# A change to a kernel

A Trainium2 kernel in raw Bass. Each change is traced through the code before it is run; then its result is given, and at the end why.

## The inputs

From the reference program:

~~~python
kernel_name = 'mk_vit_tower_postln_d4_tok_img256_r4_822c09'
~~~

The reference program's inputs, by name, type and shape:

~~~text
x: float32 [16, 3, 96, 96]
L0_tok_W: float32 [64, 768]
L0_tok_b: float32 [64]
L0_attn_ln_w: float32 [64]
L0_attn_ln_b: float32 [64]
L0_attn_Wu: float32 [64, 128]
L0_attn_bu: float32 [128]
L0_attn_Wv: float32 [64, 128]
L0_attn_bv: float32 [128]
L0_attn_Wbase: float32 [64, 128]
L0_attn_bbase: float32 [128]
L0_attn_q_w: float32 [1, 128]
L0_attn_q_b: float32 [1, 128]
L0_attn_k_w: float32 [1, 128]
L0_attn_k_b: float32 [1, 128]
L0_attn_w_rel: float32 [2047]
L0_attn_Wo: float32 [128, 64]
L0_attn_bo: float32 [64]
L0_ffn_gate_w: float32 [64, 8]
L0_ffn_gate_b: float32 [8]
L0_ffn_w1: float32 [8, 64, 256]
L0_ffn_b1: float32 [8, 256]
L0_ffn_w2: float32 [8, 256, 64]
L0_ffn_b2: float32 [8, 64]
L1_attn_nu_log: float32 [64]
L1_attn_theta_log: float32 [64]
L1_attn_gamma_log: float32 [64]
L1_attn_B_re: float32 [64, 64]
L1_attn_B_im: float32 [64, 64]
L1_attn_C_re: float32 [64, 64]
L1_attn_C_im: float32 [64, 64]
L1_ffn_router_w: float32 [8, 64]
L1_ffn_w1: float32 [8, 64, 64]
L1_ffn_b1: float32 [8, 64]
L1_ffn_w2: float32 [8, 64, 64]
L1_ffn_b2: float32 [8, 64]
L2_attn_Wq: float32 [64, 64]
L2_attn_Wk: float32 [64, 64]
L2_attn_Wv: float32 [64, 64]
L2_attn_Wo: float32 [64, 64]
L2_ffn_gamma: float32 [64]
L2_ffn_beta: float32 [64]
L2_ffn_Wr: float32 [64, 8]
L2_ffn_br: float32 [8]
L2_ffn_W1: float32 [8, 64, 128]
L2_ffn_b1: float32 [8, 128]
L2_ffn_W2: float32 [8, 128, 64]
L2_ffn_b2: float32 [8, 64]
L3_attn_W: float32 [64, 64]
L3_ffn_W1: float32 [64, 256]
L3_ffn_b1: float32 [256]
L3_ffn_Wg: float32 [256, 8]
L3_ffn_bg: float32 [8]
L3_ffn_Wd: float32 [8, 256, 64]
L3_ffn_bd: float32 [8, 64]
~~~

## The kernel

This version passes the check below. Parts that the changes do not touch are left out, as marked.

~~~python
from contextlib import ExitStack
import numpy as np
import concourse.bass as bass
from concourse import mybir
ALU = mybir.AluOpType
ACT = mybir.ActivationFunctionType
AX = mybir.AxisListType.X
F32 = mybir.dt.float32
BF16 = mybir.dt.bfloat16
I32 = mybir.dt.int32
P = 128
IMAGES, SIDE, PATCH, CHANNELS = 16, 96, 16, 3
POS = (SIDE // PATCH) ** 2
TOK = IMAGES * POS
D = 64
HALF = TOK // 2
TT, NT = 96, HALF // 96
PER = IMAGES // 2
IN_K = CHANNELS * PATCH * PATCH // P
E = 8
CAP = -(-5 * TOK // (4 * E))
MPE = 1024
HEADS, DH, TOP = 4, 16, 8
SPAD = 40
QT = 5
FT = 5
NEG = -1.0e30
EPS = 1e-5
FMAX = 3.4028234e38
PI = float(np.pi)
WIDTHS = [
# ... lines 32 to 45 left out
OFF = {}
_at = 0
for _name, _w in WIDTHS:
    OFF[_name] = (_at, _at + _w)
    _at += _w
WCOLS = _at
GROUPS = {"tok": ("tok_w", "gamma_log"), "a0": ("bu", "bo_row"), "f0": ("gate_w", "w1_0"), "f0b": ("w2_0", "w2_0"),
          "cen": ("lru_c1", "b2_2"), "r1": ("lru_b1", "w1_1"), "r2": ("wq2", "w1_2"), "r3": ("W3", "Wd")}
CONST_WIDTHS = [("ident", P), ("ident2", P), ("centre", P), ("mean", 2), ("rope_c", POS), ("rope_s", POS), ("sign", 1),
                ("first", E)]
COFF = {}
# ... lines 57 to 60 left out
CCOLS = _at
BCONST_WIDTHS = [("ones_tri", 2 * TT), ("ident", P), ("id2", D), ("selk", QT * P)]
BOFF = {}
# ... lines 64 to 67 left out
BCOLS = _at
SEL1, SEL2 = 2 * E * P, E * P
SEMS = """tok_w const bconst sels maskk patch0 patch1 patch2 patch3 patch4 patch5
# ... lines 71 to 79 left out
k_done q_done v2_done q_hi q_parts k_parts k_bounce k_bcast v2_ready score_mm score_red exp2_in exp2_out
prob2 prob2_t prob2_copied ctx2_done ctx2_ready
x3_done x3_ready s3_done h3_t h3_copied exp3_in exp3_out p3_ready p3_t p3_copied
h3_ready y3_done comb3_done wd_c bias3 bias3_c bias3_split hres hres_in tile3 ss
out_act out_dve stored""".split()
def tower(nc, patches, weights, consts, bconsts, sels, maskk, bias3, scratch, out):
    with ExitStack() as ctx:
        def sb(name, shape, dt=F32):
            return ctx.enter_context(nc.sbuf_tensor(name, shape, dt))
        S = {n: ctx.enter_context(nc.semaphore(n)) for n in SEMS}
        X = sb("patch_sb", [P, IN_K, TOK])
        WT = sb("weights_sb", [P, WCOLS])
        CT = sb("consts_sb", [P, CCOLS])
        BT = sb("bconsts_sb", [P, BCOLS], BF16)
        SL = sb("selectors", [P, SEL1 + SEL2], BF16)
        def w(name, rows=P, r0=0):
            a, b = OFF[name]
            return WT[r0:r0 + rows, a:b]
        def c(name, rows=P, r0=0):
            a, b = COFF[name]
            return CT[r0:r0 + rows, a:b]
        def cb(name, rows=P, r0=0):
            a, b = BOFF[name]
            return BT[r0:r0 + rows, a:b]
        HP = sb("h", [P, HALF])
        XN = sb("xn", [P, HALF])
        XC = sb("centred", [P, HALF])
        SQ = sb("squares", [P, HALF])
        SD = sb("std", [P, 4 * NT])
        WRG, BRC = sb("router2_gamma", [P, 2 * E]), sb("router2_bias", [TT, E])
        RS = sb("rstd", [TT, 4 * NT])
        eps = sb("eps", [P, 2])
        ones = sb("ones", [1, HALF])
        csum = sb("row_sums", [P, 32])
        U, B1, B2 = (sb(n, [P, TOK]) for n in ("u_sb", "base_sb", "base_sw_sb"))
        V = sb("v_sb", [P, 8, P])
        QP, QS, KP, KS = (sb(n, [P, TOK]) for n in ("qp", "qs", "kp", "ks"))
        QF, KF = sb("q_rot", [P, TOK]), sb("k_rot", [P, TOK])
        ST, KT = sb("s_biased", [P, 8, POS]), sb("kernel_T", [P, 8, POS])
        UC = sb("u_ctx", [P, TOK])
        lg = sb("logits_sb", [P, 2 * NT, E])
        ex = sb("exp_sb", [P, 2 * NT, E])
        t8 = [sb(f"gate_tmp{i}", [P, 2 * NT, E]) for i in range(4)]
# ... lines 123 to 127 left out
        CTF = sb("combine_parts_T32", [P, HALF])
        idle_in = sb("idle_operand", [P, 512], BF16)
        RING, GRING = 8, 4
        HR = sb("hidden", [P, RING, 2, HALF])
        HG = sb("hidden_gated", [P, GRING, 2, HALF])
        RY = sb("guard_y", [P, HALF])
# ... lines 134 to 143 left out
        WC, WS = sb("lru_wc", [P, TOK]), sb("lru_ws", [P, TOK])
        QA = sb("q_parts12", [P, QT * P], BF16)
        QB = sb("q_part3_sel", [P, QT * P], BF16)
        q2b = sb("q2_tmp", [D, QT * P], BF16)
        qres = sb("q_rest", [P, QT * P])
        KB = sb("k_parts_img", [P, POS * D], BF16)
        k1f = sb("k_rest", [TT, NT * P])
        kp3 = sb("k_parts_tok", [TT, 3, NT * P], BF16)
        SC = sb("scores", [P, QT, HEADS, SPAD])
        REP = sb("scores_rest", [P, QT, HEADS, SPAD])
        PR = sb("probs", [P, QT, HEADS, 64])
        top = sb("top8", [P, QT, HEADS, 8])
        d20 = [sb(f"row_stat{i}", [P, QT * HEADS]) for i in range(2)]
        PT = sb("probs_T", [P, 2, QT * P])
        VB = sb("v_blockdiag", [P, 2, IMAGES, 2 * DH])
        CX = sb("ctx2_sb", [P, HALF])
        XT = sb("x3_T", [P, HALF])
# ... lines 161 to 163 left out
        ET = sb("probs3_T", [POS, 8, P])
        HB = sb("h_by_image", [POS, PER, P])
        HH = HR[:, 0:2, :, :].rearrange("p c h n -> p c (h n)")
        BR = sb("bias3_rows", [65, E * D])
        BT3, BR3 = sb("bias3_bf", [65, E * D], BF16), sb("bias3_rest", [65, E * D])
        BD3 = sb("bias3_parts", [65, E * D], BF16)
        one3 = sb("ones_bf", [65, P], BF16)
        YM = X[:, :, :].rearrange("p k t -> p (k t)")[:, 0:FT * (E + 1) * D].rearrange("p (i d e) -> p i d e", e=E + 1, d=D)
        R = sb("residual", [P, FT, D])
        R2, ss = sb("residual_sq", [P, FT, D]), sb("square_sums", [P, FT])
        O = sb("out_sb", [P, FT, D])
        warm = sb("table_warm", [1, 32])
        PS = ctx.enter_context(nc.psum_tensor("ps", [P, 8, 512], F32))
        ZA, ZB, G, YB, MB = 0, 2, 4, 6, 7
        def two(bank, rows=P, r0=0):
            return PS[r0:r0 + rows, bank:bank + 2, 0:HALF]
        def flat2(bank, n, rows=P):
            return PS[0:rows, bank:bank + 2, :].rearrange("p b f -> p (b f)")[:, 0:n]
        def halves(ap):
            return ap.rearrange("p (h n) -> p h n", h=2)
        psY = PS[:, YB, 0:HALF]
# ... lines 185 to 190 left out
        def cols(t):
            return slice(t * TT, (t + 1) * TT)
        def rows(h):
            return slice(h * 64, h * 64 + 64)
        def img(b):
            return (b % 2) * 64, b // 2
        FFN = {0: (2 * E, lambda ch: ch // 2), 1: (E // 2, lambda ch: ch), 2: (E, lambda ch: ch)}
        BASE = {0: 0, 1: 2 * E, 2: 2 * E + E // 2}
        GBASE = {0: 0, 1: E, 2: E + E // 2}
        CHUNKS = 2 * E + E // 2 + E
# ... lines 201 to 203 left out
            def load(group, sem):
                a, b = OFF[GROUPS[group][0]][0], OFF[GROUPS[group][1]][1]
                sp.dma_start(WT[:, a:b], weights[:, a:b]).then_inc(S[sem], 16)
# ... lines 207 to 244 left out
        def _(pool):
            steps = [0]
            def link(ins):
                steps[0] += 1
                ins.then_inc(S["pool_step"], 1)
                pool.wait_ge(S["pool_step"], steps[0])
            def gates32(n):
                pool.wait_ge(S["comb_t"], n + 1)
                pool.tensor_copy(CTF[0:6 * E, :], CT3[0:6 * E, :]).then_inc(S["ctf_ready"], 1)
# ... lines 254 to 268 left out
            link(pool.memset(ck[:, 0:1], 1.0))
            link(pool.memset(sk[:, 0:1], 0.0))
            link(pool.memset(rr[:, 0:TOK:POS], 0.0))
            pool.wait_ge(S["bconst"], 16)
            pool.tensor_copy(KB[0:64, :].rearrange("p (s e) -> p s e", s=POS),
                             cb("id2", 64).unsqueeze(1).to_broadcast([64, POS, D])).then_inc(S["idrep"], 1)
            pool.wait_ge(S["idrep"], 1)
            pool.tensor_copy(QB[64:120, :], cb("selk", 56, 64)).then_inc(S["idrep"], 1)
            pool.wait_ge(S["idrep"], 2)
            gates32(0)
            pool.wait_ge(S["lru_sin"], 2)
            link(pool.tensor_scalar(rr[:, :], rr[:, :], par[:, 1:2], None, ALU.mult))
# ... lines 281 to 297 left out
            pool.tensor_scalar(Sin[:, :], sk[:, :], par[:, 3:4], c("sign"), ALU.mult, ALU.mult).then_inc(S["lru_tab"], 1)
            pool.tensor_scalar(Cout[:, :], ck[:, :], c("sign"), None, ALU.mult).then_inc(S["lru_tab"], 1)
            pool.tensor_scalar(Sout[:, :], sk[:, :], -1.0, None, ALU.mult).then_inc(S["lru_tab"], 1)
            gates32(1)
            pool.wait_ge(S["w_r2"], 16)
            pool.tensor_scalar(WRG[:, :], w("Wr"), w("gam2"), None, ALU.mult).then_inc(S["wr_gam"], 1)
            gates32(2)
            pool.wait_ge(S["bias3_c"], 1)
            link(pool.tensor_copy(BD3[0:1, :], BR[0:1, :]))
            for r in (32, 64):
# ... lines 308 to 310 left out
            link(pool.tensor_copy(BT3[64:65, :], BR3[64:65, :]))
            pool.tensor_tensor(BD3[64:65, :], BR3[64:65, :], BT3[64:65, :], ALU.subtract).then_inc(S["bias3_split"], 1)
        @block.tensor
        def _(pe):
            mm = pe.matmul
            def idle(n, bank):
                for _ in range(n):
                    mm(PS[:, bank, :], idle_in[:, 0:P], idle_in[:, :], start=True, stop=True)
            def variance(k):
                idle(2, ZA)
                pe.wait_ge(S["sq"], k + 1)
                for t in range(NT):
                    last = mm(psVar[:, 2 * t:2 * t + 2], SQ[:, cols(t)], c("mean"), start=True, stop=True)
                last.then_inc(S["var"], 1)
            def broadcast(dst, at):
                for t in range(NT):
                    for h in range(2):
                        last = mm(dst[rows(h), cols(t)], RS[:, at + 2 * t + h:at + 2 * t + h + 1].to_broadcast([TT, D]),
                                  c("ident", TT)[:, 0:TT], start=True, stop=True)
                last.then_inc(S["bc"], 1)
            def spread(k):
                idle(1 if k in (1, 3) else 3, ZA)
                pe.wait_ge(S["rs"], k + 1)
                broadcast(psBC, 0)
                idle(2, ZA)
            def residual(name, stop=False):
                mm(psY, c(name), HP[:, :], start=True, stop=stop, skip_group_check=True)
            def logits(n, src, weight):
                for t in range(NT):
                    last = mm(PS[0:TT, MB, 2 * E * t:2 * E * (t + 1)], src[:, cols(t)], weight, start=True, stop=True)
                last.then_inc(S["logits"], 1)
            def ffn(n, src):
# ... lines 343 to 346 left out
                def up(ch):
                    z = ZA if ch % 2 == 0 else ZB
                    if ch >= 2:
                        pe.wait_ge(S["act_out"], BASE[n] + ch - 1)
                    for h in range(2):
                        last = mm(PS[:, z + h, 0:HALF], w1[rows(h), ch, :], src[rows(h), :], start=True, stop=True)
                    last.then_inc(S["z_done"], 1)
                def gate(g, before):
                    for h in range(2):
                        if before > 0:
                            pe.wait_ge(S["gated"], 2 * (BASE[n] + before - 1) + h + 1)
                        mm(PS[:, G + h, 0:HALF], sel[:, g, h, :], CT3[:, :], start=True, stop=True)\
                            .then_inc(S["gates"], 1)
                def down(ch):
                    pe.wait_ge(S["gated"], 2 * (BASE[n] + ch) + 2)
                    for h in range(2):
                        last = mm(PS[rows(h), YB, 0:HALF], w2[:, ch, :], HG[:, ch % GRING, h, :],
                                  start=False, stop=(ch == chunks - 1), skip_group_check=True)
                    last.then_inc(S["y_done"], 1)
# ... lines 366 to 391 left out
                for ch in range(chunks):
# ... lines 393 to 397 left out
                    if n == 2 and ch == 2:
                        pe.wait_ge(S["hp"], 6)
                        mm(psY, c("ident"), HP[:, :], start=False, stop=False, skip_group_check=True)
                    if ch > 0:
                        down(ch - 1)
                    if early[1] + ch < chunks:
                        up(early[1] + ch)
                down(chunks - 1)
            pe.wait_ge(S["still"], 1)
            pe.wait_ge(S["filled"], 3)
            pe.wait_ge(S["tok_w"], 16)
            for j in range(2):
                mm(PS[:, ZB + j, :].rearrange("p (a e) -> p a e", a=4), ones[0:1, 0:P],
                   w("bv_row", 1).unsqueeze(1).to_broadcast([1, 4, P]), start=True, stop=False, skip_group_check=True)
            idle(2, ZA)
            pe.wait_ge(S["rows_c"], 2)
            mm(psY, w("tok_b_row", 1), ones[0:1, :], start=True, stop=False, skip_group_check=True)
            tokw = w("tok_w").rearrange("p (k d) -> p k d", k=IN_K)
            for k in range(IN_K):
                pe.wait_ge(S[f"patch{k}"], 16)
# ... lines 418 to 441 left out
            pe.wait_ge(S["silu_base"], 2)
            idle(8, G)
            pe.wait_ge(S["q_ready"], 1)
            idle(6, G)
            pe.wait_ge(S["k_ready"], 1)
            for b in range(IMAGES):
                r0, q = img(b)
                last = mm(PS[r0:r0 + POS, ZA, q * POS:(q + 1) * POS], KF[:, b * POS:(b + 1) * POS],
                          QF[:, b * POS:(b + 1) * POS], start=True, stop=True)
            last.then_inc(S["qk_done"], 1)
            idle(4, G)
            pe.wait_ge(S["kern_ready"], 1)
            pe.wait_ge(S["silu_v"], 1)
            for b in range(IMAGES):
                r0, q = img(b)
                last = mm(PS[:, ZB + b % 2, q * POS:(q + 1) * POS], V[r0:r0 + POS, q, :],
                          KT[r0:r0 + POS, q, :], start=True, stop=True)
            last.then_inc(S["ctx_done"], 1)
            pe.wait_ge(S["silu_u"], 1)
            pe.wait_ge(S["wo_c"], 1)
            pe.wait_ge(S["hp"], 1)
            residual("ident")
            mm(psY, w("bo_row", 1), ones[0:1, :], start=False, stop=False, skip_group_check=True)
            idle(3, MB)
            pe.wait_ge(S["uc_ready"], 1)
            for h in range(2):
                last = mm(PS[rows(h), YB, 0:HALF], w("Wo"), UC[:, h * HALF:(h + 1) * HALF],
# ... lines 469 to 475 left out
            pe.wait_ge(S["w_f0b"], 16)
            pe.wait_ge(S["hp"], 2)
            ffn(0, HP)
            idle(2, ZA)
# ... lines 480 to 631 left out
            def n3(q):
                return 64 if q == 0 else P
            def tok3(q, ch):
                return HH[:, ch, 4 * P:TOK] if q == 0 else HH[:, ch, (q - 1) * P:q * P]
            def y3(q):
                return PS[0:n3(q), 4 if q == 0 else q - 1, :]
            for h in range(2):
                mm(PS[32 * h:32 * h + 32, YB, 0:D], HP[:, 2 * P:HALF], c("ident")[:, rows(h)], start=True, stop=True)
            for q in range(1, FT):
                last = mm(PS[:, YB, q * D:(q + 1) * D], HP[:, ((q - 1) % 2) * P:((q - 1) % 2 + 1) * P],
                          c("ident")[:, rows((q - 1) // 2)], start=True, stop=True)
            last.then_inc(S["hres"], 1)
            pe.wait_ge(S["bias3_split"], 1)
            wd = w("Wd").rearrange("p (c f) -> p c f", c=2)
            def bias(q):
                mm(y3(q), one3[:, 0:n3(q)], BD3[:, :], start=True, stop=False, skip_group_check=True)
            def part(q, ch):
                return mm(y3(q), tok3(q, ch), wd[:, ch, :], start=False, stop=(ch == 1), skip_group_check=True)
            def logit(q, ch):
                return mm(PS[0:n3(q), MB, q * E:(q + 1) * E], tok3(q, ch), w("Wg")[:, ch * E:(ch + 1) * E],
                          start=False, stop=(ch == 1), skip_group_check=True)
            bias(0)
            mm(PS[:, MB, 0:FT * E], idle_in[:, 0:P], idle_in[:, 0:FT * E], start=True, stop=False, skip_group_check=True)
            pe.wait_ge(S["wd_c"], 2)
            pe.wait_ge(S["h3_ready"], 2)
            logit(0, 0)
            part(0, 0)
            for q in range(1, FT):
                logit(q, 0)
            bias(1)
            bias(2)
            pe.wait_ge(S["h3_ready"], 4)
            for q in range(FT):
                last = logit(q, 1)
            last.then_inc(S["logits"], 1)
            part(0, 1).then_inc(S["y3_done"], 1)
            bias(3)
            bias(4)
            for q in range(1, FT):
                part(q, 0)
                part(q, 1).then_inc(S["y3_done"], 1)
        @block.scalar
        def _(act):
            steps = [0]
            def link(ins):
                steps[0] += 1
                ins.then_inc(S["act_step"], 1)
                act.wait_ge(S["act_step"], steps[0])
            def square(k, sem, count):
                act.wait_ge(S[sem], count)
                act.activation(SQ[:, :], psY, ACT.Square).then_inc(S["sq"], 1)
                act.wait_ge(S["var"], k + 1)
                if k == 5:
                    act.activation(SD[0:TT, 2 * NT:4 * NT], psVar, ACT.Sqrt, bias=eps[0:TT, 1:2], scale=1.0 + EPS)\
                       .then_inc(S["sd"], 1)
                act.activation(SD[0:TT, 0:2 * NT], psVar, ACT.Sqrt, bias=eps[0:TT, 0:1]).then_inc(S["sd"], 1)
            tables = [0]
            def table(func):
                tables[0] += 1
                act.activation(warm[:, tables[0]:tables[0] + 1], warm[:, 0:1], func)
            def hidden(n, func, chunk):
                for ch in chunk:
                    at = BASE[n] + ch
                    act.wait_ge(S["z_done"], at + 1)
                    if at >= RING:
                        act.wait_ge(S["gated"], 2 * (at - RING) + 2)
                    act.activation(HR[:, at % RING, :, :], two(ZA if ch % 2 == 0 else ZB), func,
                                   bias=w(f"b1_{n}")[:, ch:ch + 1]).then_inc(S["act_out"], 1)
# ... lines 700 to 774 left out
            act.wait_ge(S["exp3_in"], 1)
            act.activation(E3[:, :, :], S3[:, :, :], ACT.Exp, scale=float(D) ** -0.5).then_inc(S["exp3_out"], 1)
            table(ACT.Sqrt)
            act.wait_ge(S["p3_t"], 1)
# ... lines 779 to 781 left out
            table(ACT.Gelu)
            act.wait_ge(S["w_r3"], 16)
            for ch in range(2):
                act.wait_ge(S["z_done"], CHUNKS + ch + 1)
                for dst, a, b in ((HH[:, ch, 0:4 * P], 0, 2 * P), (HH[:, ch, 4 * P:TOK], 2 * P, HALF)):
                    act.activation(halves(dst), two(ZA if ch == 0 else ZB)[:, :, a:b], ACT.Gelu,
                                   bias=w("b1_3")[:, ch:ch + 1]).then_inc(S["h3_ready"], 1)
            table(ACT.Exp)
            act.wait_ge(S["hres"], 1)
            act.activation(YM[0:64, 0, :, E], PS[0:64, YB, 0:D], ACT.Copy).then_inc(S["hres_in"], 1)
            act.activation(YM[:, 1:FT, :, E], PS[:, YB, D:FT * D].rearrange("p (q d) -> p q d", d=D), ACT.Copy)\
               .then_inc(S["hres_in"], 1)
            act.wait_ge(S["exp_in"], 4)
            act.activation(ex[:, 0:FT, :], t8[0][:, 0:FT, :], ACT.Exp).then_inc(S["exp_out"], 1)
            table(ACT.Sqrt)
            def squares3(q):
                p = 64 if q == 0 else P
                act.wait_ge(S["tile3"], q + 1)
                act.activation(R2[0:p, q, :], R[0:p, q, :], ACT.Square, accum_out=ss[0:p, q:q + 1]).then_inc(S["ss"], 1)
            def root3(a, b):
                act.wait_ge(S["ss"], b)
                act.activation(SD[:, a:b], ss[:, a:b], ACT.Sqrt, bias=eps[:, 0:1], scale=1.0 / D).then_inc(S["sd"], 1)
            def out3(q):
                p = 64 if q == 0 else P
                act.activation(O[0:p, q, :], R[0:p, q, :], ACT.Copy, scale=m6[5][0:p, q:q + 1]).then_inc(S["out_act"], 1)
            for q in range(3):
                squares3(q)
# ... lines 809 to 818 left out
        def _(dve):
            steps = [0]
            def step(ins):
                steps[0] += 1
                ins.then_inc(S["dve_step"], 1)
            def sync():
                dve.wait_ge(S["dve_step"], steps[0])
            def link(ins):
                step(ins)
                sync()
            def centre_rows(a, parts, groups, sem):
                x = WT[0:parts, a:a + groups * D].rearrange("p (g d) -> p g d", d=D)
                link(dve.tensor_reduce(csum[0:parts, 0:groups], x, AX, ALU.add))
                sums = csum[0:parts, 0:groups].unsqueeze(2).to_broadcast([parts, groups, D])
                dve.scalar_tensor_tensor(x, sums, -1.0 / D, x, ALU.mult, ALU.add).then_inc(S[sem], 1)
            def variance(k):
                dve.wait_ge(S["sq"], k + 1)
                dve.tensor_copy(XC[:, :], psY).then_inc(S["xc"], 1)
                dve.wait_ge(S["sd"], k + 1 if k < 5 else k + 2)
                n = 4 * NT if k == 5 else 2 * NT
                dve.reciprocal(RS[:, 0:n], SD[0:TT, 0:n]).then_inc(S["rs"], 1)
            def normalise(k, dst, sem):
                dve.wait_ge(S["bc"], k + 1 if k < 5 else k + 2)
                dve.tensor_tensor(dst, XC[:, :], psBC, ALU.mult).then_inc(S[sem], 1)
            def col(x, p, n):
                return x[0:p, 0:n].unsqueeze(2).to_broadcast([p, n, E])
            def t_(x, p, n):
                return x[0:p, 0:n, :]
            def top_first(dst, score, best, tmp, mxi, p, n):
                link(dve.tensor_tensor(t_(tmp, p, n), t_(score, p, n), col(best, p, n), ALU.is_equal))
                link(dve.tensor_tensor(t_(tmp, p, n), t_(tmp, p, n),
                                       c("first", p).unsqueeze(1).to_broadcast([p, n, E]), ALU.mult))
                link(dve.tensor_reduce(mxi[0:p, 0:n], t_(tmp, p, n), AX, ALU.max))
                link(dve.tensor_tensor(t_(dst, p, n), t_(tmp, p, n), col(mxi, p, n), ALU.is_equal))
            def split_gates(n):
                link(dve.tensor_copy(comb3[:, :, 0:E], comb[0:TT, :, :]))
                link(dve.tensor_tensor(t8[1][0:TT, :, :], comb[0:TT, :, :], comb3[:, :, 0:E], ALU.subtract))
                link(dve.tensor_copy(comb3[:, :, E:2 * E], t8[1][0:TT, :, :]))
                dve.tensor_tensor(comb3[:, :, 2 * E:3 * E], t8[1][0:TT, :, :], comb3[:, :, E:2 * E],
                                  ALU.subtract).then_inc(S["comb_split"], 1)
                if n == 2:
                    normalise(5, HP[:, :], "hp")
                dve.wait_ge(S["comb_turned"], n + 1)
                dve.tensor_copy(CT3[0:6 * E, :], psCT).then_inc(S["comb_t"], 1)
# ... lines 863 to 868 left out
                dve.tensor_tensor(m6[1][0:p, :], m6[4][0:p, :], m6[0][0:p, :], ALU.subtract).then_inc(S["exp_in"], 1)
# ... lines 870 to 877 left out
            def gate_hidden(n):
                chunks, gate_of = FFN[n]
                for ch in range(chunks):
                    at = BASE[n] + ch
                    dve.wait_ge(S["act_out"], at + 1)
                    if at >= GRING:
                        dve.wait_ge(S["y_done"], at - GRING + 1)
                    for h in range(2):
                        dve.wait_ge(S["gates"], 2 * (GBASE[n] + gate_of(ch)) + h + 1)
                        dve.tensor_tensor(HG[:, at % GRING, h, :], HR[:, at % RING, h, :], PS[:, G + h, 0:HALF], ALU.mult)\
                           .then_inc(S["gated"], 1)
# ... lines 889 to 902 left out
            normalise(0, QF[:, 0:HALF], "hp")
            dve.wait_ge(S["hp"], 1)
            dve.tensor_scalar(XN[:, :], QF[:, 0:HALF], w("ln_w"), w("ln_b"), ALU.mult, ALU.add).then_inc(S["xn"], 1)
            dve.wait_ge(S["w_a0"], 16)
            centre_rows(OFF["Wo"][0], P, 1, "dve_step")
            steps[0] += 1
            sync()
            centre_rows(OFF["bo_row"][0], 1, 2, "wo_c")
            dve.wait_ge(S["wo_c"], 1)
            dve.wait_ge(S["w_cen"], 16)
            centre_rows(OFF["lru_c1"][0], P, (OFF["b2_2"][1] - OFF["lru_c1"][0]) // D, "cen_c")
            tab_c = c("rope_c").unsqueeze(1).to_broadcast([P, IMAGES, POS])
            tab_s = c("rope_s").unsqueeze(1).to_broadcast([P, IMAGES, POS])
            def imgs(x):
                return x[:, :].rearrange("p (b n) -> p b n", b=IMAGES)
            def parity(x):
                return x[:, :].rearrange("p (q a n) -> p a q n", a=2, n=POS)
# ... lines 920 to 922 left out
            link(dve.tensor_tensor(imgs(QS), imgs(QS), tab_s, ALU.mult))
            dve.tensor_tensor(QF[:, :], QP[:, :], QS[:, :], ALU.add).then_inc(S["q_ready"], 1)
            dve.wait_ge(S["rope_in"], 3)
            step(dve.tensor_tensor(imgs(KP), imgs(KP), tab_c, ALU.mult))
            dve.wait_ge(S["rope_in"], 4)
            link(dve.tensor_tensor(imgs(KS), imgs(KS), tab_s, ALU.mult))
            dve.tensor_tensor(KF[:, :], KP[:, :], KS[:, :], ALU.add).then_inc(S["k_ready"], 1)
            dve.wait_ge(S["qk_done"], 1)
            s8 = PS[:, ZA, 0:8 * POS].rearrange("p (q m) -> p q m", q=8)
            link(dve.scalar_tensor_tensor(ST[:, :, :], s8, 1.0 / MPE,
                                          w("bias_rel").unsqueeze(1).to_broadcast([P, 8, POS]), ALU.mult, ALU.add))
            dve.scalar_tensor_tensor(KT[:, :, :], ST[:, :, :], 0.0, ST[:, :, :], ALU.max, ALU.mult)\
               .then_inc(S["kern_ready"], 1)
            dve.wait_ge(S["silu_u"], 1)
            dve.wait_ge(S["ctx_done"], 1)
            dve.tensor_tensor(parity(UC), parity(U), PS[:, ZB:ZB + 2, 0:8 * POS].rearrange("p a (q n) -> p a q n", q=8),
                              ALU.mult).then_inc(S["uc_ready"], 1)
            def router(n, scaled):
                p, k = TT, 2 * NT
                dve.wait_ge(S["logits"], n + 1)
                if scaled is not None:
                    dve.wait_ge(S["rs"], scaled + 1)
                    link(dve.tensor_tensor(lg[0:p, :, :], psL, col(RS, p, k), ALU.mult))
                if n == 0:
                    link(dve.tensor_tensor(lg[0:p, :, :], lg[0:p, :, :],
                                           w("gb0", p).unsqueeze(1).to_broadcast([p, k, E]), ALU.add))
                if n == 2:
                    link(dve.tensor_tensor(lg[0:p, :, :], psL, RS[:, 2 * NT:4 * NT].unsqueeze(2).to_broadcast([p, k, E]),
                                           ALU.mult))
                    link(dve.tensor_tensor(lg[0:p, :, :], lg[0:p, :, :],
                                           BRC[:, :].unsqueeze(1).to_broadcast([p, k, E]), ALU.add))
            def in_order(x):
                return x.rearrange("p (h t) e -> p h t e", h=2)
            def by_tile(x):
                return x.rearrange("p (t h) e -> p h t e", h=2)
# ... lines 958 to 986 left out
            def by_image(ap):
                return ap[:, :].rearrange("p (h b n) -> p h b n", h=2, b=8)
            def over_images(tab):
                return tab[:, :].unsqueeze(1).unsqueeze(1).to_broadcast([P, 2, 8, POS])
# ... lines 991 to 1007 left out
            def by_half(x):
                return x.rearrange("p (h t e) -> p h t e", h=2, t=NT)
# ... lines 1010 to 1014 left out
            dve.tensor_tensor(kp3[:, 2, :], k1f[:, :], kp3[:, 1, :], ALU.subtract).then_inc(S["k_parts"], 1)
            def slots(x, r0=0, n=P):
                return x[r0:r0 + n, :].rearrange("p (j h r) -> p h j r", j=QT, h=2)
            dve.wait_ge(S["q_done"], 1)
# ... lines 1019 to 1025 left out
            dve.wait_ge(S["q_parts"], 2)
            dve.tensor_tensor(QB[0:64, :], qres[0:64, :], q2b[:, :], ALU.subtract).then_inc(S["q_parts"], 1)
            dve.wait_ge(S["wr_bet_mm"], 1)
            dve.tensor_tensor(BRC[:, :], PS[0:TT, MB, 0:E], w("br", TT), ALU.add).then_inc(S["wr_bet"], 1)
            dve.wait_ge(S["w_r3"], 16)
            wd = w("Wd").rearrange("p (c d e) -> p c d e", c=2, e=E)
            wd_sums = csum[:, 0:2 * E].rearrange("p (c e) -> p c e", c=2)
            link(dve.tensor_reduce(wd_sums, w("Wd").rearrange("p (c d e) -> p c e d", c=2, e=E), AX, ALU.add))
            for ch in range(2):
                dve.scalar_tensor_tensor(wd[:, ch], wd_sums[:, ch].unsqueeze(1).to_broadcast([P, D, E]), -1.0 / D,
                                         wd[:, ch], ALU.mult, ALU.add).then_inc(S["wd_c"], 1)
            dve.wait_ge(S["bias3"], 16)
            b3 = BR[:, :].rearrange("p (d e) -> p d e", e=E)
            b3_sums = csum[0:65, 2 * E:3 * E]
            link(dve.tensor_reduce(b3_sums, BR[:, :].rearrange("p (d e) -> p e d", e=E), AX, ALU.add))
            dve.scalar_tensor_tensor(b3, b3_sums.unsqueeze(1).to_broadcast([65, D, E]), -1.0 / D, b3, ALU.mult, ALU.add)\
               .then_inc(S["bias3_c"], 1)
            n = 0
            for j in range(QT):
                for g in range(j + 1):
                    keys = min(8, POS - 8 * g)
                    dve.wait_ge(S["score_mm"], n + 1)
                    dve.tensor_reduce(SC[:, j, :, 8 * g:8 * g + keys].rearrange("p h s -> p s h"),
                                      PS[:, n % 4, 0:keys * D].rearrange("p (s h d) -> p s h d", h=HEADS, d=DH),
                                      AX, ALU.max).then_inc(S["score_red"], 1)
                    n += 1
            dve.wait_ge(S["score_red"], n)
# ... lines 1053 to 1064 left out
            def row20(x):
                return x.unsqueeze(2).to_broadcast([P, QT * HEADS, SPAD])
# ... lines 1067 to 1074 left out
            dve.wait_ge(S["prob2_t"], 1)
            dve.tensor_copy(PT[:, 0, :], flat2(ZA, QT * P)).then_inc(S["prob2_copied"], 1)
            variance(5)
            dve.wait_ge(S["bc"], 6)
            link(dve.tensor_tensor(XN[:, :], XC[:, :], psBC2, ALU.mult))
            dve.tensor_scalar(XN[:, :], XN[:, :], w("gam2"), w("bet2"), ALU.mult, ALU.add).then_inc(S["xn"], 1)
            router(2, None)
            top2(2)
            gate_hidden(2)
            variance(6)
            normalise(6, HP[:, :], "hp")
            dve.wait_ge(S["s3_done"], 1)
            s3 = PS[:, ZA:ZA + 2, 0:4 * POS].rearrange("p h (q m) -> p h q m", q=4)
            def row3(x):
                return x[:, :].rearrange("p (h q) -> p h q", h=2).unsqueeze(3).to_broadcast([P, 2, 4, POS])
            def by3(x):
                return x[:, :, :].rearrange("p (h q) m -> p h q m", h=2)
# ... lines 1092 to 1094 left out
            link(dve.tensor_reduce(r3[1][:, :], E3[:, :, :], AX, ALU.add))
            link(dve.reciprocal(r3[2][:, :], r3[1][:, :]))
            dve.tensor_tensor(by3(E3), by3(E3), row3(r3[2]), ALU.mult).then_inc(S["p3_ready"], 1)
            variance(7)
            normalise(7, HP[:, :], "hp")
            dve.wait_ge(S["logits"], 4)
            psL3 = PS[:, MB, 0:FT * E].rearrange("p (i e) -> p i e", e=E)
            link(dve.tensor_tensor(lg[:, 0:FT, :], psL3, w("bg").unsqueeze(1).to_broadcast([P, FT, E]), ALU.add))
            link(dve.tensor_reduce(m6[0][:, 0:FT], lg[:, 0:FT, :], AX, ALU.max))
            dve.tensor_tensor(t8[0][:, 0:FT, :], lg[:, 0:FT, :], col(m6[0], P, FT), ALU.subtract).then_inc(S["exp_in"], 1)
            top_first(t8[2], lg, m6[0], t8[1], m6[1], P, FT)
            dve.wait_ge(S["exp_out"], 4)
            link(dve.tensor_reduce(m6[2][:, 0:FT], ex[:, 0:FT, :], AX, ALU.add))
            link(dve.reciprocal(m6[3][:, 0:FT], m6[2][:, 0:FT]))
            dve.tensor_tensor(comb[:, 0:FT, :], t8[2][:, 0:FT, :], col(m6[3], P, FT), ALU.mult).then_inc(S["comb3_done"], 1)
            dve.wait_ge(S["comb3_done"], 1)
            dve.wait_ge(S["hres_in"], 2)
            def rows3(q):
                return 64 if q == 0 else P
            def gated3(q):
                p = rows3(q)
                dve.wait_ge(S["y3_done"], q + 1)
                step(dve.tensor_tensor(YM[0:p, q, :, 0:E],
                                       PS[0:p, 4 if q == 0 else q - 1, :].rearrange("p (d e) -> p d e", e=E),
                                       comb[0:p, q, :].unsqueeze(1).to_broadcast([p, D, E]), ALU.mult))
            def summed3(q):
                p = rows3(q)
                sync()
                dve.tensor_reduce(R[0:p, q, :], YM[0:p, q, :, :], AX, ALU.add).then_inc(S["tile3"], 1)
            def rstd3(n, a, b):
                dve.wait_ge(S["sd"], 10 + n)
                dve.reciprocal(m6[5][:, a:b], SD[:, a:b]).then_inc(S["rs"], 1)
# ... lines 1127 to 1135 left out
def _constants():
    cst = np.zeros((P, CCOLS), np.float32)
    bcs = np.zeros((P, BCOLS), np.float32)
    def put(dst, off, name, a, r0=0):
        s, e = off[name]
        dst[r0:r0 + a.shape[0], s:e] = a.reshape(a.shape[0], -1)
# ... lines 1142 to 1152 left out
    put(cst, COFF, "first", np.tile(E - np.arange(E), (P, 1)))
# ... lines 1154 to 1159 left out
    put(bcs, BOFF, "selk", np.tile((np.arange(IMAGES)[:, None] == image) & real, (3, 1)).astype(np.float32), 64)
# ... lines 1161 to 1172 left out
def _pack(i):
    pk = np.zeros((P, WCOLS), np.float32)
    def put(name, a, r0=0):
        s, e = OFF[name]
        pk[r0:r0 + a.shape[0], s:e] = a.reshape(a.shape[0], -1)
    def col(name, a):
        put(name, a.reshape(-1, 1))
    def both(name, a):
        put(name, a)
        put(name, a, 64)
    def diag(name, a):
        r, n = a.shape
        s, e = OFF[name]
        pk[0:r, s:s + n] = a
        pk[r:2 * r, s + n:e] = a
    def over(name, a):
        put(name, np.tile(a.reshape(1, -1), (P, 1)))
    def swap(a):
        return np.concatenate([a[..., 64:], a[..., :64]], -1)
    put("tok_w", i["L0_tok_W"].T.reshape(IN_K, P, D).transpose(1, 0, 2))
    put("tok_b_row", np.tile(i["L0_tok_b"], 2).reshape(1, -1))
# ... lines 1194 to 1209 left out
    at = np.arange(POS)
    both("bias_rel", i["L0_attn_w_rel"][MPE - 1 + at[:, None] - at[None, :]])
    put("Wo", i["L0_attn_Wo"])
    put("bo_row", np.tile(i["L0_attn_bo"], 2).reshape(1, -1))
    def parts(name, b2):
        diag(name, np.tile(b2, (3, 1)))
# ... lines 1216 to 1251 left out
def kernel(**inputs):
# ... lines 1253 to 1258 left out
    arrays = {
# ... lines 1260 to 1265 left out
        "bias3": np.tile(i["L3_ffn_bd"].T.reshape(1, -1), (3, 1)).astype(np.float32),
    }
    nc = bacc.Bacc("TRN2", target_bir_lowering=False, num_devices=1)
    args = [nc.dram_tensor(n, a.shape, mybir.dt.from_np(a.dtype), kind="ExternalInput").ap()
            for n, a in arrays.items()]
    scratch = nc.dram_tensor("k_scratch", (3, TOK, D), BF16, kind="Internal").ap()
    out = nc.dram_tensor("out_0", (TOK, D), F32, kind="ExternalOutput").ap()
# ... lines 1273 to 1276 left out
~~~

## The check

Each version is built for the chip and then run in the instruction-level simulator with its race detector on. The run must end, and the outputs must be finite and agree with the reference within bounds. A version can fail by a data race, a semaphore race, a deadlock, NaN or inf, wrong values, a read of memory that it has not written, or a refusal by the build. The simulator fills memory that was never written with NaN and refuses most reads of bytes that still belong to an earlier tile.

## Change 1, to the kernel above

~~~diff
--- before.py
+++ after.py
@@ -80,7 +80,7 @@
 k_done q_done v2_done q_hi q_parts k_parts k_bounce k_bcast v2_ready score_mm score_red exp2_in exp2_out
 prob2 prob2_t prob2_copied ctx2_done ctx2_ready
 x3_done x3_ready s3_done h3_t h3_copied exp3_in exp3_out p3_ready p3_t p3_copied
-h3_ready y3_done comb3_done wd_c bias3 bias3_c bias3_split hres hres_in tile3 ss
+h3_ready y3_done comb3_done wd_c logits3_T logits3_in bias3 bias3_c bias3_split hres hres_in tile3 ss
 out_act out_dve stored""".split()
 def tower(nc, patches, weights, consts, bconsts, sels, maskk, bias3, scratch, out):
     with ExitStack() as ctx:
@@ -109,7 +109,7 @@
         WRG, BRC = sb("router2_gamma", [P, 2 * E]), sb("router2_bias", [TT, E])
         RS = sb("rstd", [TT, 4 * NT])
         eps = sb("eps", [P, 2])
-        ones = sb("ones", [1, HALF])
+        ones = sb("ones", [P, HALF])
         csum = sb("row_sums", [P, 32])
         U, B1, B2 = (sb(n, [P, TOK]) for n in ("u_sb", "base_sb", "base_sw_sb"))
         V = sb("v_sb", [P, 8, P])
@@ -169,6 +169,7 @@
         BD3 = sb("bias3_parts", [65, E * D], BF16)
         one3 = sb("ones_bf", [65, P], BF16)
         YM = X[:, :, :].rearrange("p k t -> p (k t)")[:, 0:FT * (E + 1) * D].rearrange("p (i d e) -> p i d e", e=E + 1, d=D)
+        LT = sb("logits3_T", [P, P + 64])
         R = sb("residual", [P, FT, D])
         R2, ss = sb("residual_sq", [P, FT, D]), sb("square_sums", [P, FT])
         O = sb("out_sb", [P, FT, D])
@@ -269,12 +270,6 @@
             link(pool.memset(ck[:, 0:1], 1.0))
             link(pool.memset(sk[:, 0:1], 0.0))
             link(pool.memset(rr[:, 0:TOK:POS], 0.0))
-            pool.wait_ge(S["bconst"], 16)
-            pool.tensor_copy(KB[0:64, :].rearrange("p (s e) -> p s e", s=POS),
-                             cb("id2", 64).unsqueeze(1).to_broadcast([64, POS, D])).then_inc(S["idrep"], 1)
-            pool.wait_ge(S["idrep"], 1)
-            pool.tensor_copy(QB[64:120, :], cb("selk", 56, 64)).then_inc(S["idrep"], 1)
-            pool.wait_ge(S["idrep"], 2)
             gates32(0)
             pool.wait_ge(S["lru_sin"], 2)
             link(pool.tensor_scalar(rr[:, :], rr[:, :], par[:, 1:2], None, ALU.mult))
@@ -298,6 +293,12 @@
             pool.tensor_scalar(Sin[:, :], sk[:, :], par[:, 3:4], c("sign"), ALU.mult, ALU.mult).then_inc(S["lru_tab"], 1)
             pool.tensor_scalar(Cout[:, :], ck[:, :], c("sign"), None, ALU.mult).then_inc(S["lru_tab"], 1)
             pool.tensor_scalar(Sout[:, :], sk[:, :], -1.0, None, ALU.mult).then_inc(S["lru_tab"], 1)
+            pool.wait_ge(S["bconst"], 16)
+            pool.tensor_copy(KB[0:64, :].rearrange("p (s e) -> p s e", s=POS),
+                             cb("id2", 64).unsqueeze(1).to_broadcast([64, POS, D])).then_inc(S["idrep"], 1)
+            pool.wait_ge(S["idrep"], 1)
+            pool.tensor_copy(QB[64:120, :], cb("selk", 56, 64)).then_inc(S["idrep"], 1)
+            pool.wait_ge(S["idrep"], 2)
             gates32(1)
             pool.wait_ge(S["w_r2"], 16)
             pool.tensor_scalar(WRG[:, :], w("Wr"), w("gam2"), None, ALU.mult).then_inc(S["wr_gam"], 1)
@@ -404,14 +405,14 @@
                         up(early[1] + ch)
                 down(chunks - 1)
             pe.wait_ge(S["still"], 1)
+            idle(6, ZA)
             pe.wait_ge(S["filled"], 3)
             pe.wait_ge(S["tok_w"], 16)
             for j in range(2):
-                mm(PS[:, ZB + j, :].rearrange("p (a e) -> p a e", a=4), ones[0:1, 0:P],
-                   w("bv_row", 1).unsqueeze(1).to_broadcast([1, 4, P]), start=True, stop=False, skip_group_check=True)
-            idle(2, ZA)
+                mm(PS[:, ZB + j, :].rearrange("p (a e) -> p a e", a=4), ones[:, 0:P],
+                   w("bv_row").unsqueeze(1).to_broadcast([P, 4, P]), start=True, stop=False, skip_group_check=True)
             pe.wait_ge(S["rows_c"], 2)
-            mm(psY, w("tok_b_row", 1), ones[0:1, :], start=True, stop=False, skip_group_check=True)
+            mm(psY, w("tok_b_row"), ones[:, :], start=True, stop=False, skip_group_check=True)
             tokw = w("tok_w").rearrange("p (k d) -> p k d", k=IN_K)
             for k in range(IN_K):
                 pe.wait_ge(S[f"patch{k}"], 16)
@@ -442,14 +443,19 @@
             pe.wait_ge(S["silu_base"], 2)
             idle(8, G)
             pe.wait_ge(S["q_ready"], 1)
-            idle(6, G)
+            idle(4, G)
+            pe.wait_ge(S["silu_u"], 1)
+            pe.wait_ge(S["hp"], 1)
+            residual("ident")
             pe.wait_ge(S["k_ready"], 1)
             for b in range(IMAGES):
                 r0, q = img(b)
                 last = mm(PS[r0:r0 + POS, ZA, q * POS:(q + 1) * POS], KF[:, b * POS:(b + 1) * POS],
                           QF[:, b * POS:(b + 1) * POS], start=True, stop=True)
             last.then_inc(S["qk_done"], 1)
-            idle(4, G)
+            pe.wait_ge(S["wo_c"], 1)
+            mm(psY, w("bo_row"), ones[:, :], start=False, stop=False, skip_group_check=True)
+            idle(2, G)
             pe.wait_ge(S["kern_ready"], 1)
             pe.wait_ge(S["silu_v"], 1)
             for b in range(IMAGES):
@@ -457,12 +463,7 @@
                 last = mm(PS[:, ZB + b % 2, q * POS:(q + 1) * POS], V[r0:r0 + POS, q, :],
                           KT[r0:r0 + POS, q, :], start=True, stop=True)
             last.then_inc(S["ctx_done"], 1)
-            pe.wait_ge(S["silu_u"], 1)
-            pe.wait_ge(S["wo_c"], 1)
-            pe.wait_ge(S["hp"], 1)
-            residual("ident")
-            mm(psY, w("bo_row", 1), ones[0:1, :], start=False, stop=False, skip_group_check=True)
-            idle(3, MB)
+            idle(4, MB)
             pe.wait_ge(S["uc_ready"], 1)
             for h in range(2):
                 last = mm(PS[rows(h), YB, 0:HALF], w("Wo"), UC[:, h * HALF:(h + 1) * HALF],
@@ -647,27 +648,28 @@
                 mm(y3(q), one3[:, 0:n3(q)], BD3[:, :], start=True, stop=False, skip_group_check=True)
             def part(q, ch):
                 return mm(y3(q), tok3(q, ch), wd[:, ch, :], start=False, stop=(ch == 1), skip_group_check=True)
-            def logit(q, ch):
-                return mm(PS[0:n3(q), MB, q * E:(q + 1) * E], tok3(q, ch), w("Wg")[:, ch * E:(ch + 1) * E],
+            def logits_T(ch):
+                for q in range(1, FT):
+                    mm(PS[32 * (q - 1):32 * (q - 1) + E, MB, 0:P], w("Wg")[:, ch * E:(ch + 1) * E], tok3(q, ch),
+                       start=False, stop=(ch == 1), skip_group_check=True)
+                return mm(PS[0:E, MB, P:P + 64], w("Wg")[:, ch * E:(ch + 1) * E], tok3(0, ch),
                           start=False, stop=(ch == 1), skip_group_check=True)
             bias(0)
-            mm(PS[:, MB, 0:FT * E], idle_in[:, 0:P], idle_in[:, 0:FT * E], start=True, stop=False, skip_group_check=True)
+            mm(PS[:, MB, 0:P + 64], idle_in[:, 0:P], idle_in[:, 0:P + 64], start=True, stop=False, skip_group_check=True)
+            pe.wait_ge(S["h3_ready"], 2)
+            logits_T(0)
+            pe.wait_ge(S["h3_ready"], 4)
+            logits_T(1).then_inc(S["logits3_T"], 1)
             pe.wait_ge(S["wd_c"], 2)
-            pe.wait_ge(S["h3_ready"], 2)
-            logit(0, 0)
             part(0, 0)
+            pe.wait_ge(S["logits3_in"], 1)
+            mm(PS[:, G + 1, E:FT * E].rearrange("p (g e) -> p g e", e=E), LT[:, 0:P],
+               c("ident").rearrange("p (g r) -> p g r", r=32)[:, :, 0:E], start=True, stop=True)
+            mm(PS[0:64, G + 1, 0:E], LT[:, P:P + 64], c("ident")[:, 0:E], start=True, stop=True)\
+                .then_inc(S["logits"], 1)
+            part(0, 1).then_inc(S["y3_done"], 1)
             for q in range(1, FT):
-                logit(q, 0)
-            bias(1)
-            bias(2)
-            pe.wait_ge(S["h3_ready"], 4)
-            for q in range(FT):
-                last = logit(q, 1)
-            last.then_inc(S["logits"], 1)
-            part(0, 1).then_inc(S["y3_done"], 1)
-            bias(3)
-            bias(4)
-            for q in range(1, FT):
+                bias(q)
                 part(q, 0)
                 part(q, 1).then_inc(S["y3_done"], 1)
         @block.scalar
@@ -786,13 +788,15 @@
                 for dst, a, b in ((HH[:, ch, 0:4 * P], 0, 2 * P), (HH[:, ch, 4 * P:TOK], 2 * P, HALF)):
                     act.activation(halves(dst), two(ZA if ch == 0 else ZB)[:, :, a:b], ACT.Gelu,
                                    bias=w("b1_3")[:, ch:ch + 1]).then_inc(S["h3_ready"], 1)
+            act.wait_ge(S["logits3_T"], 1)
+            act.activation(LT[:, :], PS[:, MB, 0:P + 64], ACT.Copy).then_inc(S["logits3_in"], 1)
             table(ACT.Exp)
+            act.wait_ge(S["exp_in"], 4)
+            act.activation(ex[:, 0:FT, :], t8[0][:, 0:FT, :], ACT.Exp).then_inc(S["exp_out"], 1)
             act.wait_ge(S["hres"], 1)
             act.activation(YM[0:64, 0, :, E], PS[0:64, YB, 0:D], ACT.Copy).then_inc(S["hres_in"], 1)
             act.activation(YM[:, 1:FT, :, E], PS[:, YB, D:FT * D].rearrange("p (q d) -> p q d", d=D), ACT.Copy)\
                .then_inc(S["hres_in"], 1)
-            act.wait_ge(S["exp_in"], 4)
-            act.activation(ex[:, 0:FT, :], t8[0][:, 0:FT, :], ACT.Exp).then_inc(S["exp_out"], 1)
             table(ACT.Sqrt)
             def squares3(q):
                 p = 64 if q == 0 else P
@@ -908,9 +912,6 @@
             steps[0] += 1
             sync()
             centre_rows(OFF["bo_row"][0], 1, 2, "wo_c")
-            dve.wait_ge(S["wo_c"], 1)
-            dve.wait_ge(S["w_cen"], 16)
-            centre_rows(OFF["lru_c1"][0], P, (OFF["b2_2"][1] - OFF["lru_c1"][0]) // D, "cen_c")
             tab_c = c("rope_c").unsqueeze(1).to_broadcast([P, IMAGES, POS])
             tab_s = c("rope_s").unsqueeze(1).to_broadcast([P, IMAGES, POS])
             def imgs(x):
@@ -933,10 +934,18 @@
                                           w("bias_rel").unsqueeze(1).to_broadcast([P, 8, POS]), ALU.mult, ALU.add))
             dve.scalar_tensor_tensor(KT[:, :, :], ST[:, :, :], 0.0, ST[:, :, :], ALU.max, ALU.mult)\
                .then_inc(S["kern_ready"], 1)
+            dve.wait_ge(S["wo_c"], 1)
+            dve.wait_ge(S["w_cen"], 16)
+            cen_at, cen_n = OFF["lru_c1"][0], (OFF["b2_2"][1] - OFF["lru_c1"][0]) // D
+            cen = WT[:, cen_at:cen_at + cen_n * D].rearrange("p (g d) -> p g d", d=D)
+            step(dve.tensor_reduce(csum[:, 0:cen_n], cen, AX, ALU.add))
             dve.wait_ge(S["silu_u"], 1)
             dve.wait_ge(S["ctx_done"], 1)
             dve.tensor_tensor(parity(UC), parity(U), PS[:, ZB:ZB + 2, 0:8 * POS].rearrange("p a (q n) -> p a q n", q=8),
                               ALU.mult).then_inc(S["uc_ready"], 1)
+            sync()
+            dve.scalar_tensor_tensor(cen, csum[:, 0:cen_n].unsqueeze(2).to_broadcast([P, cen_n, D]), -1.0 / D, cen,
+                                     ALU.mult, ALU.add).then_inc(S["cen_c"], 1)
             def router(n, scaled):
                 p, k = TT, 2 * NT
                 dve.wait_ge(S["logits"], n + 1)
@@ -1027,16 +1036,9 @@
             dve.tensor_tensor(QB[0:64, :], qres[0:64, :], q2b[:, :], ALU.subtract).then_inc(S["q_parts"], 1)
             dve.wait_ge(S["wr_bet_mm"], 1)
             dve.tensor_tensor(BRC[:, :], PS[0:TT, MB, 0:E], w("br", TT), ALU.add).then_inc(S["wr_bet"], 1)
-            dve.wait_ge(S["w_r3"], 16)
-            wd = w("Wd").rearrange("p (c d e) -> p c d e", c=2, e=E)
-            wd_sums = csum[:, 0:2 * E].rearrange("p (c e) -> p c e", c=2)
-            link(dve.tensor_reduce(wd_sums, w("Wd").rearrange("p (c d e) -> p c e d", c=2, e=E), AX, ALU.add))
-            for ch in range(2):
-                dve.scalar_tensor_tensor(wd[:, ch], wd_sums[:, ch].unsqueeze(1).to_broadcast([P, D, E]), -1.0 / D,
-                                         wd[:, ch], ALU.mult, ALU.add).then_inc(S["wd_c"], 1)
             dve.wait_ge(S["bias3"], 16)
             b3 = BR[:, :].rearrange("p (d e) -> p d e", e=E)
-            b3_sums = csum[0:65, 2 * E:3 * E]
+            b3_sums = csum[0:65, 0:E]
             link(dve.tensor_reduce(b3_sums, BR[:, :].rearrange("p (d e) -> p e d", e=E), AX, ALU.add))
             dve.scalar_tensor_tensor(b3, b3_sums.unsqueeze(1).to_broadcast([65, D, E]), -1.0 / D, b3, ALU.mult, ALU.add)\
                .then_inc(S["bias3_c"], 1)
@@ -1083,6 +1085,11 @@
             gate_hidden(2)
             variance(6)
             normalise(6, HP[:, :], "hp")
+            dve.wait_ge(S["w_r3"], 16)
+            dve.wait_ge(S["bias3_c"], 1)
+            wd = w("Wd").rearrange("p (c d e) -> p c d e", c=2, e=E)
+            wd_sums = csum[:, E:3 * E].rearrange("p (c e) -> p c e", c=2)
+            step(dve.tensor_reduce(wd_sums, w("Wd").rearrange("p (c d e) -> p c e d", c=2, e=E), AX, ALU.add))
             dve.wait_ge(S["s3_done"], 1)
             s3 = PS[:, ZA:ZA + 2, 0:4 * POS].rearrange("p h (q m) -> p h q m", q=4)
             def row3(x):
@@ -1095,10 +1102,14 @@
             link(dve.tensor_reduce(r3[1][:, :], E3[:, :, :], AX, ALU.add))
             link(dve.reciprocal(r3[2][:, :], r3[1][:, :]))
             dve.tensor_tensor(by3(E3), by3(E3), row3(r3[2]), ALU.mult).then_inc(S["p3_ready"], 1)
+            sync()
+            for ch in range(2):
+                dve.scalar_tensor_tensor(wd[:, ch], wd_sums[:, ch].unsqueeze(1).to_broadcast([P, D, E]), -1.0 / D,
+                                         wd[:, ch], ALU.mult, ALU.add).then_inc(S["wd_c"], 1)
             variance(7)
             normalise(7, HP[:, :], "hp")
             dve.wait_ge(S["logits"], 4)
-            psL3 = PS[:, MB, 0:FT * E].rearrange("p (i e) -> p i e", e=E)
+            psL3 = PS[:, G + 1, 0:FT * E].rearrange("p (i e) -> p i e", e=E)
             link(dve.tensor_tensor(lg[:, 0:FT, :], psL3, w("bg").unsqueeze(1).to_broadcast([P, FT, E]), ALU.add))
             link(dve.tensor_reduce(m6[0][:, 0:FT], lg[:, 0:FT, :], AX, ALU.max))
             dve.tensor_tensor(t8[0][:, 0:FT, :], lg[:, 0:FT, :], col(m6[0], P, FT), ALU.subtract).then_inc(S["exp_in"], 1)
@@ -1108,7 +1119,6 @@
             link(dve.reciprocal(m6[3][:, 0:FT], m6[2][:, 0:FT]))
             dve.tensor_tensor(comb[:, 0:FT, :], t8[2][:, 0:FT, :], col(m6[3], P, FT), ALU.mult).then_inc(S["comb3_done"], 1)
             dve.wait_ge(S["comb3_done"], 1)
-            dve.wait_ge(S["hres_in"], 2)
             def rows3(q):
                 return 64 if q == 0 else P
             def gated3(q):
@@ -1119,6 +1129,7 @@
                                        comb[0:p, q, :].unsqueeze(1).to_broadcast([p, D, E]), ALU.mult))
             def summed3(q):
                 p = rows3(q)
+                dve.wait_ge(S["hres_in"], 1 if q == 0 else 2)
                 sync()
                 dve.tensor_reduce(R[0:p, q, :], YM[0:p, q, :, :], AX, ALU.add).then_inc(S["tile3"], 1)
             def rstd3(n, a, b):
~~~

### Trace

1. Hunks in order.
- Semaphores `logits3_T`, `logits3_in` added.
- `ones` grows from 1 to P partitions; `LT` [P, 192] fp32 added.
- Pool: the KB/QB identity and selector copies move after the LRU tables.
- PE start: idles move; the bias-row matmuls use all 128 rows.
- PE attention: `residual("ident")` goes before the qk matmuls, the `bo_row` matmul after them.
- PE tail: logits computed transposed in bank MB (7), copied to LT, turned back into bank G+1 (5); biases 1 to 4 go later.
- ACT tail: LT copy added; the exp precedes the hres copies.
- DVE: centring of the cen group, Wd and csum columns move; `psL3` reads bank 5; the hres_in wait moves into `summed3`.

2. Are rows 1 to 127 of `ones` written before PE reads them? PE waits for `filled` at 3. The fill itself is among left-out lines. The printed diff changes no memset, so a fill written over `ones[:, :]` would widen with the shape, while one fixed at row 0 would leave NaN. This cannot be decided from print. Allocation does not grow here, since a [1, HALF] tensor reserves its bytes on every partition.

3. Do the other rows of the bias operands contribute? `pk = np.zeros((P, WCOLS))`, and `put` places `tok_b_row` and `bo_row` as one row at r0 = 0. Rows 1 to 127 are zero, so K = 128 adds zeros. The DMA loads all rows: `WT[:, a:b]`. `centre_rows(..., 1, 2, "wo_c")` touches only row 0. The `bv_row` put is left out. Its wait `tok_w` ≥ 16 is kept. For `bo_row`, wo_c ≥ 1 follows DVE's wait on `w_a0`, so the DMA is covered.

4. Idle at the start: `idle(6, ZA)` runs after `still` ≥ 1, the wait that preceded the PE stream before. It writes bank 0 only, while the open bv groups are in banks 2 and 3 and come later. Nothing is cleared.

5. Pool move. Does anything before the tables need `idrep`? The Pool lines in between use ck, sk, rr and par, not KB or QB. Both copies still precede `gates32(1)`. The printed uses of QB and the K parts are in the layer-2 score stage. The copies' own waits are on `bconst`, a DMA, and on `idrep`, which Pool raises itself, and no cycle shows on the printed lines. The PE waits on `idrep` are not printed.

6. Early residual. It starts psY (bank 6) and reads HP. Old waits: silu_u, wo_c, hp 1. New waits: silu_u 1 and hp 1, both before it. wo_c concerns only Wo and bo_row, and is waited before the `bo_row` matmul. DVE read psY into XC before `normalise(0)`, which raises hp, and no printed DVE line after that writes HP. Between the start and the Wo matmuls, the stream writes banks 0, 4, 2/3 and 7, and bank 6 only by the `bo_row` matmul, with start=False. None clears bank 6. Could silu_u depend on k_ready? U is needed only by the uc product. The ACT lines are left out, but a projection's SiLU needs no kernel value.

7. Centring of the cen group. `csum` was last read by the bo_row op; `dve.wait_ge(S["wo_c"], 1)` orders the new reduce behind it. The reduce is a `step`, the UC product follows, then `sync()` waits for it before `cen` reads csum. UC does not touch csum or cen. PE's ctx matmuls need kern_ready, already raised, so `ctx_done` arrives. A PE wait on `cen_c` earlier than the Wo matmul would be a cycle; the visible PE stream from q_ready to uc_ready has none. Lines 418 to 441 are unseen.

8. csum for bias3 and Wd. bias3 uses 0:8 and Wd uses 8:24, so they do not overlap. The cen reader precedes both on DVE's FIFO, with many linked operations between. Wd's reduce follows w_r3 and bias3_c. The r3 links raise dve_step in order after the step, and the later `sync()` covers the reduce. Nothing printed writes csum between. wd_c reaches 2 before `variance(7)`, so PE's later wait is met.

9. Transposed logits. Does PE read Wg before its DMA is known? The wd_c wait moved behind it, but `h3_ready` ≥ 2 comes from ACT after `act.wait_ge(S["w_r3"], 16)`. That closes it. The idle matmul with start=True writes MB columns 0:192 on 128 partitions and sets every bit, adding the same idle operand as before. For q = 1, output partitions 0:8; q = 2, 32:40; q = 4, 96:104; columns 0:128. For q = 0: partitions 0:8, columns 128:192. The shapes are lhsT [128, 8] and rhs [128, 128] or [128, 64]. Starts 0/32/64/96 are legal column tiles by the Trainium skill's TensorE page. tok3(q, 1) is read only after h3_ready ≥ 4.

10. Copy and return. ACT waits logits3_T, raised by the last MB matmul; matmuls complete in order, so MB is whole and PE writes it no more. All 128 rows by 192 columns were written, so LT is full. Return: out[t, g, e] = Σ LT[k, t]·ident[k, 32g+e] = LT[32g+e, t], the logit of q = g+1. Columns E:5E hold 4×8. The q = 0 matmul gives LT[e, 128+t] on 64 rows. Its start=True clears bits of quadrants 0 and 1 but not data, so columns 8:40 survive.

11. Does psL3 meet unwritten bytes? It reads 128 rows of bank 5, columns 0:8, and rows 64:127 are not written here. The old idle matmul zeroed them in MB. In bank 5 the gates matmul `PS[:, G + h, 0:HALF]` wrote all partitions in earlier layers, so the bytes are written and finite. Max subtraction keeps exp finite with a sum of at least 1. Only 64 rows of q = 0 are used later. Stale, but harmless.

12. Bank conflicts. During DVE's read of bank 5, PE writes bank 4 and banks 0 to 3; ACT waits for `exp_in` 4 and reads bank 6 only afterwards. `bias(q)` for q ≥ 1 now comes after h3_ready 4, so Gelu has left banks 0 to 3. y3(0) is bank 4, distinct from G+1. The `logits` count reaches 4 on the last return matmul.

13. A cycle among engines? ACT: copy LT, wait exp_in 4. DVE needs logits 4. PE needs wd_c (already 2) and logits3_in (ACT's copy, earlier than its exp_in wait). The exp follows, then the hres copies wait only on `hres`, raised long before. DVE's exp_out 4 does not need hres_in. No cycle.

14. YM. `gated3` writes YM[..., 0:E] while ACT may write YM[..., E]: disjoint words at a 36-byte pitch. This is a race only to a detector working on bounding ranges. The reduce reads all nine after `hres_in` ≥ 1 for q = 0 (the first copy covers rows 0:64 of tile 0) and ≥ 2 otherwise. In each case the count matches ACT's order.

15. Weighing. No certain fault follows from the printed lines. Residual doubts are the unseen fill of `ones`, an unseen early `cen_c` wait, and interleaved YM writes. LT adds 768 bytes per partition. The riskiest new access is DVE's read of bank 5 rows 64 to 127, closed by the earlier full-partition gates matmul. The forecast is a pass.

Verdict before the run: it passes the check (chance of passing: 83 in 100).

### Result

The version passed the check. It also gave the right result on a Trainium2 chip.

## Why change 1 passed

A near version failed with a data race:

~~~text
PsumBankConflict: PSUM bank conflict (core 0): PE WRITE(ps) and the earlier PE WRITE(ps) both use PSUM bank 5, partitions 0-31, and nothing orders them: the earlier instruction is PE instruction #695 and engine PE is only synchronized with PE instructions through #693. PSUM collision: two Tensor Engine matmuls from different row tiles (stationary operands at SBUF partitions 0 and 32, tiling mode 32x128) write the same PSUM bank quadrant (partitions 0-127 and 0-127) without ordering. The PE array runs different row tiles of one tiling mode concurrently; on trn2 this is NRT error 1004 (PSUM_COLLISION) at 4 or more fp32 columns per matmul and silently wrong sums at 1-2 columns.
[cut]
~~~

From that version to this one:

~~~diff
--- before.py
+++ after.py
@@ -664,8 +664,7 @@
             part(0, 0)
             pe.wait_ge(S["logits3_in"], 1)
-            for q in range(1, FT):
-                r0 = 32 * (q - 1)
-                mm(PS[:, G + 1, q * E:(q + 1) * E], LT[r0:r0 + E, 0:P], c("ident", E, r0)[:, r0:r0 + E], start=True, stop=True)
-            mm(PS[0:64, G + 1, 0:E], LT[0:E, P:P + 64], c("ident", E)[:, 0:E], start=True, stop=True)\
+            mm(PS[:, G + 1, E:FT * E].rearrange("p (g e) -> p g e", e=E), LT[:, 0:P],
+               c("ident").rearrange("p (g r) -> p g r", r=32)[:, :, 0:E], start=True, stop=True)
+            mm(PS[0:64, G + 1, 0:E], LT[:, P:P + 64], c("ident")[:, 0:E], start=True, stop=True)\
                 .then_inc(S["logits"], 1)
             part(0, 1).then_inc(S["y3_done"], 1)
~~~

The easiest place to break is the return of the transposed logits into bank 5. The live rows of `LT` start at 0, 32, 64 and 96. The near version used them as short stationary operands, `LT[r0:r0 + E, 0:P]`, each writing all 128 partitions of `PS[:, G + 1, ...]`.

Its message names stationary operands at partitions 0 and 32 in tiling mode 32x128. These are likely the `q = 1` and `q = 2` trips. PE instruction #695 was not ordered before the later one. Each matmul writes 8 fp32 columns. Disjoint columns give no protection.

The rule comes from the message and the PSUM skill page: different row tiles of one tiling mode may not write one bank and quadrant at the same time.

Here `LT[:, 0:P]` and `LT[:, P:P + 64]` both contract over 128 partitions, so both matmuls use the same full-height rows and queue order suffices. The strided view of `c("ident")` picks rows 32g to 32g+7 and zeros the others.

That needs every `LT` row to be finite. The opening matmul on `PS[:, MB, 0:P + 64]` writes all 128 rows, and ACT copies all 192 columns after `logits3_T`. The second matmul's start flag clears bits, not data, so columns 8 to 39 survive.

The trace in hindsight. The forecast was right. Steps 9 and 10 decided it: `LT` is full and the selection is correct. No step asked about row tiles. Step 9 checked column tiles only, and step 12, on bank conflicts, did not compare the two PE writes to bank 5, so the main risk stayed unclosed.

Step 6 is false in "no printed DVE line after that writes HP": `normalise(6, HP[:, :], "hp")` does, and so do the calls for 5 and 7, all much later. It also missed that `normalise(0, QF[:, 0:HALF], "hp")` writes QF; the first writer of HP is not printed.

Step 5 lists the Pool lines in between too narrowly: the copies also move past `gates32(0)`, which reads `CT3` and writes `CTF`, though still not KB or QB. Step 7 overstates the cycle. A PE wait on `cen_c` would deadlock only ahead of the ctx matmuls that raise `ctx_done`; between them and the Wo matmul it would be met, because the DVE lines up to `cen_c` then need nothing more from PE.

Steps 2, 3, 5, 6 and 7 leaned partly on left-out lines. The result settles the fill of `ones`, an early `cen_c` wait and the interleaved `YM` writes.

To carry over. When small matmuls read stationary operands at different 32-partition starts and write one PSUM bank, check the row tiles as well as the columns and column tiles. If zeros widen the contraction to 128 rows instead, check that every added row was written and is finite.
